# A change to a kernel

A Trainium2 kernel in raw Bass. Each change is traced through the code before it is run; then its result is given, and at the end why.

## The inputs

From the reference program:

~~~python
kernel_name = 'mk_early_fusion_embed_d1_tok_img1024_r4_a88a71'
~~~

The reference program's inputs, by name, type and shape:

~~~text
x: float32 [8, 64, 256, 4]
x_txt: int32 [8, 128]
L0_tok_Wq_w: float32 [64, 64]
L0_tok_Wq_b: float32 [64]
L0_tok_Wk_w: float32 [64, 64]
L0_tok_Wk_b: float32 [64]
L0_tok_Wv_w: float32 [64, 64]
L0_tok_Wv_b: float32 [64]
L0_tok_w_bias: float32 [256, 256]
L0_tok_out_w: float32 [256, 256]
L0_tok_out_b: float32 [256]
L0_tok_ln_g: float32 [256]
L0_tok_ln_b: float32 [256]
L0_tok_local_mask: bool [256, 256]
L0_txt_W_E: float32 [50257, 256]
L0_attn_Wq: float32 [256, 256]
L0_attn_bq: float32 [256]
L0_attn_Wk: float32 [256, 256]
L0_attn_bk: float32 [256]
L0_attn_Wv: float32 [256, 256]
L0_attn_bv: float32 [256]
L0_attn_Wo: float32 [256, 256]
L0_attn_bo: float32 [256]
L0_attn_emb_rel_k: float32 [1, 9, 16]
L0_attn_emb_rel_v: float32 [1, 9, 16]
L0_ffn_Wg: float32 [8, 256, 256]
L0_ffn_Wu: float32 [8, 256, 256]
L0_ffn_Wd: float32 [8, 256, 256]
L0_ffn_Wr: float32 [256, 8]
L0_ffn_temperature: float32 [1]
~~~

## The kernel

This version passes the check below. Parts that the changes do not touch are left out, as marked.

~~~python
from contextlib import ExitStack
import numpy as np
import concourse.bass as bass
from concourse import mybir
F32 = mybir.dt.float32
F32R = mybir.dt.float32r
BF16 = mybir.dt.bfloat16
I32 = mybir.dt.int32
U8 = mybir.dt.uint8
ALU = mybir.AluOpType
ACT = mybir.ActivationFunctionType
AX = mybir.AxisListType.X
P = 128
NB = 8
F, L, H = 64, 256, 4
E = H * F
KT = E // P
TXT = 128
T = L + TXT
TT = T // P
IT = L // P
AH, AD = 16, 16
WIN = 4
NJ = 2 * WIN + 1
NE = 8
FI = 256
FT = FI // P
SLOTS = 6
G8 = P // AD
NEG = 2
Q_PART = [0, 0, 1, 0, 2, 1]
K_PART = [0, 1, 0, 2, 0, 1]
BL = 64
BS = 32
WD_ = BL + 2 * WIN
ROW = WD_ * AH
BT = P
WB = BT + 2 * WIN
ROWB = WB * AH
RJ = NJ * AH
HH = AH // KT
HJ = NJ * HH
BPITCH = BL * ROW + BL * AH
LEAD = 8192
BAND = LEAD + (T // BL) * BPITCH + 8192
PAD = WIN
TP = T + 2 * PAD
GRP = 4
PTS = 6
VC = AD + 1
EPS = 1e-5
ITEMS = AH * TT // 2
WINS = P // BL
N_LOADS = (9, 4, 10 + 3 + NJ)
N_ZERO = 6
LAST_ROWS = 8
N_CONSTS = 11
N_BIAS_ROWS = 3
FILL_MIX = [("residual", 0), ("mix_in", 0), ("turn_x2", 0), ("mix_sums", 0), ("router", 1),
            ("mix_out", 0), ("router_zone", 1), ("mix_norm", 1), ("router_rank", 2),
            ("norm_stats", 2), ("router_pick", 1), ("turn_norm", 2), ("project_qk", 0),
            ("project_rel", 1), ("project_v", 15)]
FILL_MAXIMA = [0, 0, 1] * 8
WEIGHTS_MAXIMA, WEIGHTS_ATTEND = (10, 18), (2, 12)
VALUE_TILES = (2, 0, 1)
FILL_NEGATE = 3
FILL_OUT = [("turn_outputs", 3), ("turn_attn", 6), ("turn_weights", 1), ("rel_values", 1)]
R_DIST = 4
ZONE_LO = float(np.float32(0.5 - np.log(4.0 / 3.0)))
ZONE_HI = 0.5
CENTER = float(np.float32(1.0 / np.e))
class Signal:
    def __init__(self, sem, n, unit=1, first=0):
        self.sem, self.n, self.unit, self.first = sem, n, unit, first
    def at(self, b, k):
        return b * (self.n * self.unit) + k * self.unit + self.first
def fusion_block(nc, a, out):
    ctx = ExitStack()
    def sb(name, shape, dt=F32):
        return ctx.enter_context(nc.sbuf_tensor(name, shape, dt))
    def ps(name, shape, dt=F32):
        return ctx.enter_context(nc.psum_tensor(name, shape, dt))
    def sem(name):
        return ctx.enter_context(nc.semaphore(name))
    def sig(name, n, unit=1, first=0):
        return Signal(sem(name), n, unit, first)
    with ctx:
# ... lines 88 to 90 left out
        earlier = sb("earlier", [P, NE, NE])
# ... lines 92 to 110 left out
        wu_hi = sb("wu_hi", [P, NE, KT, FI], F32R)
        wu_lo = sb("wu_lo", [P, NE, KT, FI], F32R)
# ... lines 113 to 120 left out
        hid = sb("hid", [P, TT, E])
        q_st = sb("q_st", [P, AH, T], BF16)
        k_st = sb("k_st", [P, AH, T], BF16)
        v_one = sb("v_one", [P, TT, AH, VC])
        bands = sb("bands", [P, TT, WD_, AH])
        maxima_sb = sb("maxima", [P, TT, AH])
        neg_max = sb("neg_max", [AH // 2, 2, T], BF16)
        o_sb = sb("o_sb", [P, AH // GRP, T])
        res = sb("res", [P, TT, E])
        x2_hi = sb("x2_hi", [P, KT, T], F32R)
        x2_lo = sb("x2_lo", [P, KT, T], F32R)
        wgt = sb("wgt", [P, TT, NE])
        silu = sb("silu", [P, T])
        hT = sb("hT", [P, 3, T])
        stat = sb("stat", [P, TT, 6])
        mv = sb("mv", [P, TT, 2])
        rstd = sb("rstd", [P, TT])
        eps = sb("eps", [P, 1])
        neg_half = sb("neg_half", [P, 1])
        root_e = sb("root_e", [P, 1])
        one = sb("one", [P, 1])
        spare = sb("spare", [P, 4])
        ZF = 8192
        Z = sb("scratch", [P, ZF])
        def zone(start, *dims, rows=P):
            n = int(np.prod(dims))
            v = Z[0:rows, start:start + n]
            names = "abcd"[:len(dims)]
            if len(dims) > 1:
                v = v.rearrange(f"p ({' '.join(names)}) -> p {' '.join(names)}",
                                **{c: d for c, d in zip(names[1:], dims[1:])})
            return v
# ... lines 153 to 176 left out
        BAND_AT = ZF - TT * ROWB // 2
        band_t = Z[:, BAND_AT:ZF].bitcast(BF16).rearrange("p (i w h) -> p i w h", i=TT, h=AH)
        band_h = Z[:, 0:TT * ROWB // 2].bitcast(BF16).rearrange("p (i h w) -> p i h w", i=TT, h=AH)
        S = ps("S", [P, 8, 512])
        O, G, U = S[:, 3], S[:, 6], S[:, 7]
        D = S[:, 4:6]
        REL_BANKS = (O, S[:, 2])
        d_parts = nc.dram_tensor("d_parts", [6, P, KT, T], BF16, kind="Internal").ap()
        d_zero = nc.dram_tensor("d_zero", [2, AH, T], BF16, kind="Internal").ap()
        d_bias = nc.dram_tensor("d_bias", [2, P, KT], F32, kind="Internal").ap()
        d_emb = nc.dram_tensor("d_emb", [AD, NJ], F32, kind="Internal").ap()
        d_neg = nc.dram_tensor("d_neg", [2, 2, AH // 2, T], BF16, kind="Internal").ap()
        d_band_t = nc.dram_tensor("d_band_t", [T * ROWB], BF16, kind="Internal").ap()
        d_band_s = nc.dram_tensor("d_band_s", [BAND], F32, kind="Internal").ap()
        d_band_w = nc.dram_tensor("d_band_w", [BAND], F32, kind="Internal").ap()
        def dram(t, offset, *dims):
            return bass.AP(tensor=t.tensor, offset=offset, ap=[list(d) for d in dims])
# ... lines 194 to 230 left out
        win_done = sig("win_done", WINS * AH // 2)
# ... lines 232 to 238 left out
        att_dve = sig("att_dve", 2 * TT + 2 * KT)
        at_pe, at_act = sig("at_pe", 2), sig("at_act", 2)
        wo_pe = sig("wo_pe", TT)
        hid_bo = sig("hid_bo", 1)
        res_ready = sig("res_ready", TT)
        ln3 = sig("ln3", 3 * TT)
        x2_pe, x2_hi_done, x2_lo_done = sig("x2_pe", 2), sig("x2_hi_done", 2), sig("x2_lo_done", 2)
        r_pe = sig("r_pe", 1)
        r_act = sig("r_act", 3)
        R_STEPS = 24
        r_dve = sig("r_dve", R_STEPS)
        gate_pe, up_pe = sig("gate_pe", NE * FT), sig("up_pe", NE * FT)
        silu_done = sig("silu_done", NE * FT)
        h_done = sig("h_done", NE * FT)
        down_pe = sig("down_pe", 2 * NE)
        acc_done = sig("acc_done", NE * TT, first=1)
        stored = sig("stored", 1, 16, first=16)
        units = [("gate", 0), ("up", 0), ("gate", 1), ("up", 1)]
        for e in range(NE):
            if e + 1 < NE:
                units += [("gate", 2 * e + 2), ("up", 2 * e + 2)]
            units += [("down", e, 0), ("down", e, 1)]
            if e + 1 < NE:
                units += [("gate", 2 * e + 3), ("up", 2 * e + 3)]
        after = {"up": "hidden", "down": "accumulate"}
        def tiles_of(n):
            h = 2 * (n // 3)
            return (((h, 0), (h, 1)), ((h, 2), (h + 1, 2)), ((h + 1, 0), (h + 1, 1)))[n % 3]
# ... lines 267 to 271 left out
            def flush():
                while late:
                    steps.append(late.pop(0))
            def fill(n):
                for _ in range(min(n, len(left))):
                    unit = left.pop(0)
                    flush()
                    if owed and unit[0] == "down" and unit[2]:
                        steps.append(owed.pop())
                    steps.append(unit)
                    if unit[0] in after:
                        late.append((after[unit[0]],) + unit[1:])
                        seen[unit[0]] += 1
# ... lines 285 to 341 left out
        LATE_STEPS = ("residual", "turn_x2", "router", "router_zone", "router_rank", "router_pick",
                      "gate", "up", "down", "hidden", "accumulate", "store")
        def rounds(engine, parts):
            def do(step, b, f):
                part = parts.get(step[0])
                if part is not None:
                    part(f if step[0] in LATE_STEPS else b, *step[1:])
            for s in schedule(True, False):
                do(s, 0, None)
            with engine.Fori(1, NB - 1) as b:
                for s in schedule(True, True):
                    do(s, b, b - 1)
            for s in schedule(True, True, False):
                do(s, NB - 1, NB - 2)
            for s in schedule(False, True):
                do(s, None, NB - 1)
        def acc_of(parts):
            return TT * (parts // 2) + 2 * (parts % 2)
        def expert_half(n):
            return slice(n % 2 * NE // 2, (n % 2 + 1) * NE // 2)
        def later(b):
            return not isinstance(b, int) or b > 0
# ... lines 364 to 398 left out
            def load(g):
                assert len(groups[g]) == N_LOADS[g]
                with nc.allow_non_contiguous_dma(reason="small bias and embedding columns, once"):
                    for n, (dst, src) in enumerate(groups[g]):
                        if g == 0 and n == N_LOADS[0] - N_BIAS_ROWS:
                            sp.wait_ge(rows_zero, 4)
                        sp.dma_start(dst, src).then_inc(loaded[g], 16)
# ... lines 406 to 411 left out
            def load_x(b):
                sp.dma_start(x_in[0:F, :, :], a["x"][b]).then_inc(x_loaded.sem, 16)
                sp.dma_start(txt_idx[:], a["txt_t"][b]).then_inc(idx_loaded.sem, 16)
            def fetch(b):
                sp.wait_ge(mix_pe.sem, mix_pe.at(b, 7))
                sp.wait_ge(txt_loaded.sem, txt_loaded.at(b, 1))
                load_x(b + 1)
# ... lines 419 to 442 left out
            def load_experts(n, name, done):
                sp.dma_start(w_d[:, expert_half(n)], a[name][expert_half(n)].rearrange(
                    "e (k p) n -> p e k n", p=P)).then_inc(done, 16)
            def more_weights(b, n):
                sp.wait_ge(gu_low, n + 1)
                if n < 2:
                    load_experts(n, "L0_ffn_Wu", gu_loaded[2 + n])
                else:
                    load_experts(n, "L0_ffn_Wd", wd_loaded)
# ... lines 452 to 454 left out
                def part_out(n, done, k, out):
                    sp.wait_ge(done.sem, done.at(b, k))
                    sp.dma_start(d_parts[n], parts[n]
                                 ).then_inc(out.sem, 16)
                def stack(st, base, order):
                    for n in range(SLOTS):
                        sp.dma_start(
                            st[NEG + n:P:G8].rearrange("p h t -> p (h t)"),
                            d_parts[base + order[n]].rearrange("(d g) m t -> d (g m t)", d=AD)
                        ).then_inc(stacked.sem, 16)
# ... lines 465 to 505 left out
            def negate(b, half, seen):
                sp.wait_ge(neg_act.sem, neg_act.at(b, half + 1))
                sp.wait_ge(neg_dve.sem, neg_dve.at(b, half + 1))
                sp.dma_start(d_neg[half].rearrange("i h t -> h i t"), neg_max[:]
                             ).then_inc(neg_out.sem, 16)
                sp.wait_ge(neg_out.sem, neg_out.at(b, half + 1))
                sp.dma_start(q_st[0:NEG, half * AH // 2:(half + 1) * AH // 2], d_neg[half]
                             ).then_inc(neg_in[half].sem, 16)
# ... lines 514 to 529 left out
            def store(f):
                sp.wait_ge(acc_done.sem, acc_done.at(f, NE * TT))
                sp.dma_start(out[f].rearrange("(i p) e -> p i e", p=P), out_st).then_inc(stored.sem, 16)
# ... lines 533 to 537 left out
        def _(pe):
            def turn(dst, src, rows=P):
                return pe.transpose(dst, src, ident[0:rows, 0:rows])
# ... lines 541 to 590 left out
            def turned(src, ready, steps, done, b, bank=0):
                pe.wait_ge(ready.sem, ready.at(b, steps))
                for k in range(KT):
                    for i in range(TT):
                        last = turn(S[:, bank + k, i * P:(i + 1) * P], src[:, i, k * P:(k + 1) * P])
                    last.then_inc(done.sem, 1)
            def turn_norm(b):
                turned(xn, ln2, 3 * TT, xt_pe, b)
            banks = [S[:, 2], S[:, 0], S[:, 1], O]
            def project_qk(b):
                if not later(b):
                    pe.wait_ge(loaded[2], 16 * N_LOADS[2])
                    pe.wait_ge(consts, N_CONSTS)
                pe.wait_ge(xt_act.sem, xt_act.at(b, 2))
                for n, (w, m) in enumerate([(w_q, 0), (w_q, 1), (w_k, 0), (w_k, 1)]):
                    for k in range(KT):
                        mm = pe.matmul(banks[n][:, 0:T], w[:, k, m * P:(m + 1) * P], xn_t[:, k, :],
                                       start=(k == 0), stop=(k == KT - 1))
                    mm.then_inc(proj_pe.sem, 1)
            def project_rel(b):
                for i, copied in enumerate((2, 2, 4)):
                    pe.wait_ge(proj_act.sem, proj_act.at(b, copied))
                    for m in range(KT):
                        mm = pe.matmul(banks[i][:, 0:RJ], qf[:, m, i * P:(i + 1) * P],
                                       rel_k[:, m].rearrange("p j h -> p (j h)"),
                                       start=(m == 0), stop=(m == KT - 1))
                    mm.then_inc(proj_pe.sem, 1)
            def project_v(b):
                for i in range(TT):
                    pe.wait_ge(proj_act.sem, proj_act.at(b, (5, 7, 8)[i]))
                    for k in range(KT):
                        mm = pe.matmul(banks[(3 + i) % 4][:, 0:E], xn_t[:, k, i * P:(i + 1) * P],
                                       w_v[:, k, :], start=(k == 0), stop=(k == KT - 1))
                    mm.then_inc(proj_pe.sem, 1)
# ... lines 625 to 650 left out
            def weights_ready(b):
                pe.wait_ge(wd_loaded, 2 * 16)
                pe.wait_ge(gu_high, 4)
                pe.wait_ge(gu_low, 4)
            def negate(b, half, seen):
                pe.wait_ge(max_done.sem, max_done.at(b, (half + 1) * ITEMS // 2))
                if seen["down"]:
                    pe.wait_ge(acc_done.sem, acc_done.at(b - 1, acc_of(seen["down"])))
                if half:
                    pe.wait_ge(neg_dve.sem, neg_dve.at(b, half))
                for i in range(TT):
                    last = turn(S[0:AH // 2, 5, i * P:(i + 1) * P],
                                maxima_sb[:, i, half * AH // 2:(half + 1) * AH // 2])
                last.then_inc(neg_pe.sem, 1)
            def negated(b, half):
                pe.wait_ge(neg_dve.sem, neg_dve.at(b, half + 1))
# ... lines 667 to 697 left out
            def turn_outputs(b):
                pe.wait_ge(o_copied.sem, o_copied.at(b, AH // GRP))
                for i in range(TT):
                    for g in range(AH // GRP):
                        last = turn(S[:, i, g * P:(g + 1) * P], o_sb[:, g, i * P:(i + 1) * P])
                    last.then_inc(ot_pe.sem, 1)
            def turn_attn(b):
                turned(attn, att_dve, 2 * TT, at_pe, b)
            def turn_weights(b):
                for g in range(KT):
                    pe.wait_ge(att_dve.sem, att_dve.at(b, 2 * TT + g + 1))
                    for i in range(TT):
                        last = turn(REL_BANKS[g][0:HJ, i * P:(i + 1) * P], rel_p[:, i, g])
                    last.then_inc(rw_pe.sem, 1)
            def rel_values(b):
                pe.wait_ge(at_act.sem, at_act.at(b, KT))
                for g in range(KT):
                    pe.wait_ge(rw_act.sem, rw_act.at(b, g + 1))
                    pe.matmul(S[:, g, 0:T], rel_v[:].rearrange("p h d -> p (h d)"), rwt[:, g],
                              start=True, stop=True).then_inc(or_pe.sem, 1)
            def residual(b):
                pe.wait_ge(att_dve.sem, att_dve.at(b, 2 * TT + 2 * KT))
                pe.wait_ge(acc_done.sem, acc_done.at(b - 1, NE * TT))
                for i in range(TT):
                    dst = D[:, i // 2, (i % 2) * E:(i % 2 + 1) * E]
                    for k in range(KT):
                        mm = pe.matmul(dst, attn_t[:, k, i * P:(i + 1) * P], w_o[:, k, :],
                                       start=(k == 0), stop=(k == KT - 1))
                    mm.then_inc(wo_pe.sem, 1)
            def turn_x2(b):
                turned(xn2, ln3, 3 * TT, x2_pe, b, 6)
            def router(b):
                pe.wait_ge(x2_hi_done.sem, x2_hi_done.at(b, 2))
                pe.wait_ge(x2_lo_done.sem, x2_lo_done.at(b, 2))
                pe.wait_ge(res_ready.sem, res_ready.at(b, TT))
                for i in range(TT):
                    n = 0
                    for xs, ws in ((x2_hi, wr_hi), (x2_hi, wr_lo), (x2_lo, wr_hi)):
                        for k in range(KT):
                            mm = pe.matmul(S[:, 5, i * NE:(i + 1) * NE], xs[:, k, i * P:(i + 1) * P],
                                           ws[:, k, :], start=(n == 0), stop=(n == 3 * KT - 1))
                            n += 1
                mm.then_inc(r_pe.sem, 1)
            def hidden_tile(f, n, dst, hi, lo, done, free):
                e, m = n // FT, n % FT
                if n:
                    pe.wait_ge(free.sem, free.at(f, n))
                j = 0
                for ws, xs in ((hi, x2_hi), (hi, x2_lo), (lo, x2_hi)):
                    for k in range(KT):
                        mm = pe.matmul(dst[:, 0:T], ws[:, e, k, m * P:(m + 1) * P], xs[:, k, :],
                                       start=(j == 0), stop=(j == 3 * KT - 1))
                        j += 1
                mm.then_inc(done.sem, 1)
            def gate(f, n):
                hidden_tile(f, n, G, wg_hi, wg_lo, gate_pe, silu_done)
            def up(f, n):
                hidden_tile(f, n, U, wu_hi, wu_lo, up_pe, h_done)
            def down(f, e, part):
                if part == 0:
                    pe.wait_ge(h_done.sem, h_done.at(f, FT * (e + 1)))
                    if e == 0:
                        pe.wait_ge(r_act.sem, r_act.at(f, 1))
                if e:
                    pe.wait_ge(acc_done.sem, acc_done.at(f, acc_of(2 * e - 1 + part)))
                for i in ((0, 1), (2,))[part]:
                    for m in range(FT):
                        mm = pe.matmul(D[:, i // 2, (i % 2) * E:(i % 2 + 1) * E],
                                       hT[:, (FT * e + m) % 3, i * P:(i + 1) * P], w_d[:, e, m, :],
                                       start=(m == 0), stop=(m == FT - 1))
                mm.then_inc(down_pe.sem, 1)
            rounds(pe, {"mix_in": mix_in, "mix_sums": mix_sums, "mix_out": mix_out,
                        "turn_norm": turn_norm, "project_qk": project_qk, "project_rel": project_rel,
# ... lines 771 to 776 left out
        def _(act):
            act.wait_ge(wb_masked, 1)
            nc.scalar.activation(zone(1024, IT, L), zone(0, IT, L), ACT.Exp).then_inc(ew_exp, 1)
            act.wait_ge(ew_turned, IT)
            nc.scalar.activation(ew_t[:], S[:, 0:IT, 0:L], ACT.Copy).then_inc(ew_ready, 1)
            def mix_in(b):
                for i in range(IT):
                    act.wait_ge(mix_pe.sem, mix_pe.at(b, i + 1))
                    nc.scalar.activation(ek[:, i].rearrange("p (h d) -> p h d", h=H),
                                         S[:, i].rearrange("p (h c) -> p h c", h=H)[:, :, 0:F],
                                         ACT.Exp).then_inc(mix_act.sem, 1)
                act.wait_ge(mix_pe.sem, mix_pe.at(b, 3))
                nc.scalar.activation(eq, S[:, 2].rearrange("p (m t) -> p m t", m=KT), ACT.Exp,
                                     scale=-1.0).then_inc(mix_act.sem, 1)
            def prepare(b):
                act.wait_ge(loaded[2], 16 * N_LOADS[2])
                nc.scalar.activation(bq4[:], bq4[:], ACT.Copy, scale=AD ** -0.5).then_inc(consts, 1)
                nc.scalar.activation(wr_hi[:], w_r[:], ACT.Copy).then_inc(wr_high, 1)
            def turn_norm(b):
                if not later(b):
                    act.wait_ge(consts, N_CONSTS)
                for k in range(KT):
                    act.wait_ge(xt_pe.sem, xt_pe.at(b, k + 1))
                    nc.scalar.activation(xn_t[:, k], S[:, k, 0:T], ACT.Copy).then_inc(xt_act.sem, 1)
            banks = [S[:, 2], S[:, 0], S[:, 1], O]
            def project_qk(b):
                for n in range(4):
                    act.wait_ge(proj_pe.sem, proj_pe.at(b, n + 1))
                    dst, bias, scale = (qf, bq4, AD ** -0.5) if n < 2 else (kf, bk1, 1.0)
                    nc.scalar.activation(dst[:, n % 2], banks[n][:, 0:T], ACT.Identity,
                                         bias=bias[:, n % 2:n % 2 + 1], scale=scale
                                         ).then_inc(proj_act.sem, 1)
                    if n % 2:
                        act.wait_ge(proj_act.sem, proj_act.at(b, (2, 5)[n // 2]))
                        nc.scalar.activation(parts[n // 2 * 3], (qf, kf)[n // 2], ACT.Copy
                                             ).then_inc(proj_act.sem, 1)
            def project_rel(b):
                for i in range(TT):
                    act.wait_ge(proj_pe.sem, proj_pe.at(b, 5 + i))
                    nc.scalar.activation(rel_log[:, i], banks[i][:, 0:RJ], ACT.Copy
                                         ).then_inc(proj_act.sem, 1)
                act.wait_ge(proj_act.sem, proj_act.at(b, 9))
                nc.scalar.activation(rel_log_b, rel_log, ACT.Copy).then_inc(proj_act.sem, 1)
            def maxima(b, n):
                if n == 0:
                    act.wait_ge(band_t_in.sem, band_t_in.at(b, 1))
                pair = n // 3 + 1
                if n % 3 == 0 and pair < AH // 2:
                    heads = slice(2 * pair, 2 * pair + 2)
                    nc.scalar.activation(band_h[:, :, heads], band_t[:, :, :, heads].rearrange("p i w h -> p i h w"),
                                         ACT.Copy).then_inc(band_turned.sem, 1)
            def negate(b, half, seen):
                act.wait_ge(neg_pe.sem, neg_pe.at(b, half + 1))
                if half:
                    act.wait_ge(neg_out.sem, neg_out.at(b, 1))
                elif later(b):
                    act.wait_ge(neg_out.sem, neg_out.at(b - 1, 2))
                nc.scalar.activation(neg_max[:, 0], S[0:AH // 2, 5, 0:T], ACT.Copy, scale=-1.0
                                     ).then_inc(neg_act.sem, 1)
            def attend(b, n, seen):
                act.wait_ge(sc_add.sem, sc_add.at(b, WINS * (n + 1)))
                (h, i), (h2, _) = tiles_of(n)
                if h >= PTS and n % 3 == 0:
                    act.wait_ge(pv_done.sem, pv_done.at(b, (h - PTS) // GRP + 1))
                    act.wait_ge(win_done.sem, win_done.at(b, WINS * ((h - PTS) // 2 + 1)))
                s0 = h % PTS
                dst = p_t[:, s0:s0 + 2, i, :] if h2 > h else p_t[:, s0, 0:2, :]
                c0 = 2 * (n % 3)
                nc.scalar.activation(dst, S[:, c0:c0 + 2, PAD:PAD + T], ACT.Exp).then_inc(exp_done.sem, 1)
            def copy(b, g):
                act.wait_ge(pv_done.sem, pv_done.at(b, g + 1))
                nc.scalar.activation(o_sb[:, g], S[:, 6 + g % 2, 0:T], ACT.Copy).then_inc(o_copied.sem, 1)
            def turn_weights(b):
                for g in range(KT):
                    act.wait_ge(rw_pe.sem, rw_pe.at(b, g + 1))
                    nc.scalar.activation(rwt[:, g], REL_BANKS[g][0:HJ, 0:T], ACT.Copy).then_inc(rw_act.sem, 1)
            def turn_attn(b):
                for k in range(KT):
                    act.wait_ge(at_pe.sem, at_pe.at(b, k + 1))
                    nc.scalar.activation(attn_t[:, k], S[:, k, 0:T], ACT.Copy).then_inc(at_act.sem, 1)
            def turn_x2(b):
                for k in range(KT):
                    act.wait_ge(x2_pe.sem, x2_pe.at(b, k + 1))
                    nc.scalar.activation(x2_hi[:, k], S[:, 6 + k, 0:T], ACT.Copy).then_inc(x2_hi_done.sem, 1)
            def router(b):
                act.wait_ge(r_pe.sem, r_pe.at(b, 1))
                act.wait_ge(stored.sem, stored.at(b - 1, 1))
                nc.scalar.activation(rt[0], S[:, 5, 0:TT * NE].rearrange("p (i e) -> p i e", i=TT),
                                     ACT.Exp, scale=neg_temp[:]).then_inc(r_act.sem, 1)
                act.wait_ge(r_dve.sem, r_dve.at(b, R_DIST))
                nc.scalar.activation(rt[4], rt[3], ACT.Exp, scale=-1.0 / 0.1).then_inc(r_act.sem, 1)
                nc.scalar.activation(rt[5], rt[3], ACT.Exp, scale=-1.0 / 0.3).then_inc(r_act.sem, 1)
            def gate(f, n):
                act.wait_ge(gate_pe.sem, gate_pe.at(f, n + 1))
                if n:
                    act.wait_ge(h_done.sem, h_done.at(f, n))
                nc.scalar.activation(silu[:], G[:, 0:T], ACT.Silu).then_inc(silu_done.sem, 1)
            rounds(act, {"mix_in": mix_in, "prepare": prepare, "turn_norm": turn_norm,
                         "project_qk": project_qk, "project_rel": project_rel, "maxima": maxima,
                         "negate": negate, "attend": attend, "copy": copy, "turn_weights": turn_weights,
                         "turn_attn": turn_attn, "turn_x2": turn_x2, "router": router, "gate": gate})
        @block.vector
        def _(dve):
            for part in (wkv, wq_t, resid, x_in):
                dve.memset(part[F:P], 0.0).then_inc(rows_zero, 1)
            dve.wait_ge(rows_zero, 4)
            dve.memset(x_in[F:F + 1], 1.0).then_inc(ones_ready, 1)
            dve.memset(bands[:], 0.0).then_inc(zero_ready, 1)
            dve.memset(spare[:, 2:3], 0.0).then_inc(stored.sem, 16)
            dve.memset(spare[:, 3:4], 0.0).then_inc(acc_done.sem, 1)
            dve.wait_ge(loaded[0], 16 * N_LOADS[0])
            dve.tensor_copy(zone(1024, IT, L), Z[:, 512:640].bitcast(U8).rearrange("p (i s) -> p i s", i=IT)
                            ).then_inc(mask_float, 1)
# ... lines 890 to 896 left out
            def stats(b, sg, k, src, tiles):
                for i in range(tiles):
                    dve.bn_stats(stat[:, i], src(i)).then_inc(sg.sem, 1)
                dve.wait_ge(sg.sem, sg.at(b, k + tiles))
                dve.memset(spare[:, 0:1], 0.0)
                for i in range(tiles):
                    dve.bn_aggr(mv[:, i], stat[:, i]).then_inc(sg.sem, 1)
            def norm(b, sg, rooted, src, dst, tiles):
                dve.wait_ge(rooted.sem, rooted.at(b, 2))
                for i in range(tiles):
                    dve.tensor_scalar(dst(i), src(i), mv[:, i, 0:1], rstd[:, i:i + 1], ALU.subtract,
                                      ALU.mult).then_inc(sg.sem, 1)
            def mix_in(b):
                for i in range(IT):
                    dve.wait_ge(mix_act.sem, mix_act.at(b, i + 1))
                    dve.tensor_tensor(ekv[:, i].rearrange("p (h d) -> p h d", h=H),
                                      ek[:, i].rearrange("p (h d) -> p h d", h=H),
                                      S[:, i].rearrange("p (h c) -> p h c", h=H)[:, :, F:2 * F],
                                      ALU.mult).then_inc(mix_dve.sem, 1)
            def mix_sums(b):
                dve.wait_ge(mix_act.sem, mix_act.at(b, 3))
                dve.wait_ge(mix_pe.sem, mix_pe.at(b, 4))
                dve.scalar_tensor_tensor(dd.rearrange("p m t -> p (m t)"), eq.rearrange("p m t -> p (m t)"),
                                         1.0, O[:, 0:KT * L], ALU.add, ALU.mult).then_inc(mix_dve.sem, 1)
                dve.wait_ge(mix_dve.sem, mix_dve.at(b, 3))
                dve.reciprocal(dd, dd).then_inc(mix_dve.sem, 1)
                dve.wait_ge(mix_pe.sem, mix_pe.at(b, 5))
                dve.wait_ge(mix_dve.sem, mix_dve.at(b, 4))
                dve.tensor_tensor(y_t.rearrange("p m t -> p (m t)"), S[:, 0, 0:KT * L],
                                  dd.rearrange("p m t -> p (m t)"), ALU.mult).then_inc(mix_dve.sem, 1)
            def mixed(i):
                return S[:, 1, i * E:(i + 1) * E]
            def mix_out(b):
                dve.wait_ge(mix_pe.sem, mix_pe.at(b, 7))
                stats(b, mix_dve, 5, mixed, IT)
            def mix_norm(b):
                norm(b, mix_dve, mix_root, mixed, lambda i: hid[:, i], IT)
# ... lines 934 to 962 left out
            def norm_stats(b):
                dve.wait_ge(hid_ready.sem, hid_ready.at(b, 5))
                stats(b, ln2, 0, lambda i: hid[:, i], TT)
            def turn_norm(b):
                norm(b, ln2, ln2_root, lambda i: hid[:, i], lambda i: xn[:, i], TT)
            banks = [O, S[:, 2], S[:, 0]]
            def project_qk(b):
                for n, (src, p3) in enumerate(((qf, parts[0:3]), (kf, parts[3:6]))):
                    k = 3 * n
                    dve.wait_ge(proj_act.sem, proj_act.at(b, (3, 6)[n]))
                    if n:
                        dve.wait_ge(split.sem, split.at(b, k))
                    dve.tensor_tensor(rest, src, p3[0], ALU.subtract).then_inc(split.sem, 1)
                    dve.wait_ge(split.sem, split.at(b, k + 1))
                    dve.tensor_copy(p3[1], rest).then_inc(split.sem, 1)
                    dve.wait_ge(split.sem, split.at(b, k + 2))
                    dve.tensor_tensor(p3[2], rest, p3[1], ALU.subtract).then_inc(split.sem, 1)
            def project_v(b):
                for i in range(TT):
                    dve.wait_ge(proj_pe.sem, proj_pe.at(b, 8 + i))
                    dve.tensor_tensor(v_one[:, i, :, 0:AD],
                                      banks[i][:, 0:E].rearrange("p (h d) -> p h d", h=AH),
                                      bv_all[:].rearrange("p (h d) -> p h d", h=AH), ALU.add
                                      ).then_inc(v_done.sem, 1)
            def maxima(b, n):
                if n == 0:
                    dve.wait_ge(band_t_in.sem, band_t_in.at(b, 1))
                    dve.tensor_copy(band_h[:, :, 0:2], band_t[:, :, :, 0:2].rearrange("p i w h -> p i h w")
                                    ).then_inc(band_first.sem, 1)
                dve.wait_ge(max_pe.sem, max_pe.at(b, n + 1))
                (h, i), (h2, _) = tiles_of(n)
                dst = maxima_sb[:, i, h:h + 2] if h2 > h else maxima_sb[:, 0:2, h]
                c0 = 2 * (n % 2)
                dve.tensor_reduce(dst, S[:, c0:c0 + 2, PAD:PAD + T], AX, ALU.max).then_inc(max_done.sem, 1)
            def negate(b, half, seen):
                dve.wait_ge(neg_act.sem, neg_act.at(b, half + 1))
                dve.scalar_tensor_tensor(neg_max[:, 1], S[0:AH // 2, 5, 0:T], -1.0, neg_max[:, 0],
                                         ALU.mult, ALU.subtract).then_inc(neg_dve.sem, 1)
# ... lines 1001 to 1013 left out
            def turn_outputs(b):
                dve.wait_ge(win_done.sem, win_done.at(b, WINS * 6))
                for i in range(TT):
                    dve.wait_ge(ot_pe.sem, ot_pe.at(b, i + 1))
                    heads = S[:, i].rearrange("p (h d) -> p h d", h=AH)
                    dve.reciprocal(rden[:, i], heads[:, :, AD]).then_inc(att_dve.sem, 1)
                    dve.wait_ge(att_dve.sem, att_dve.at(b, 2 * i + 1))
                    dve.tensor_tensor(attn[:, i].rearrange("p (h d) -> p h d", h=AH), heads[:, :, 0:AD],
                                      rden[:, i].unsqueeze(2).broadcast_to([P, AH, AD]), ALU.mult
                                      ).then_inc(att_dve.sem, 1)
            def turn_weights(b):
                dve.wait_ge(relw_in.sem, relw_in.at(b, TT))
                by_j = rel_w.rearrange("p i (j h) -> p i j h", j=NJ)
                for g in range(KT):
                    heads = slice(g * HH, (g + 1) * HH)
                    dve.tensor_tensor(rel_p[:, :, g].rearrange("p i (j h) -> p i j h", j=NJ), by_j[:, :, :, heads],
                                      rden[:, :, heads].unsqueeze(2).broadcast_to([P, TT, NJ, HH]), ALU.mult
                                      ).then_inc(att_dve.sem, 1)
            def rel_values(b):
                for k in range(KT):
                    dve.wait_ge(at_act.sem, at_act.at(b, k + 1))
                    dve.wait_ge(or_pe.sem, or_pe.at(b, k + 1))
                    dve.tensor_tensor(attn_t[:, k], S[:, k, 0:T], attn_t[:, k], ALU.add).then_inc(att_dve.sem, 1)
            def residual(b):
                dve.wait_ge(hid_bo.sem, hid_bo.at(b, 1))
                for i in range(TT):
                    dve.wait_ge(wo_pe.sem, wo_pe.at(b, max(i + 1, 2)))
                    src = D[:, i // 2, (i % 2) * E:(i % 2 + 1) * E]
                    dve.tensor_tensor(res[:, i], src, hid[:, i], ALU.add).then_inc(res_ready.sem, 1)
                dve.wait_ge(res_ready.sem, res_ready.at(b, TT))
                stats(b, ln3, 0, lambda i: res[:, i], TT)
            def turn_x2(b):
                norm(b, ln3, ln3_root, lambda i: res[:, i], lambda i: xn2[:, i], TT)
                for k in range(KT):
                    dve.wait_ge(x2_hi_done.sem, x2_hi_done.at(b, k + 1))
                    dve.tensor_tensor(x2_lo[:, k], S[:, 6 + k, 0:T], x2_hi[:, k].bitcast(F32), ALU.subtract
                                      ).then_inc(x2_lo_done.sem, 1)
            def stepper(b, k):
                def step(ins):
                    k[0] += 1
                    ins.then_inc(r_dve.sem, 1)
                    dve.wait_ge(r_dve.sem, r_dve.at(b, k[0]))
                return step
            ex, inh, zone_, dist, w, fb, rank, fbw = rt[0:8]
            def router(b):
                k = [0]
                step = stepper(b, k)
                dve.wait_ge(r_act.sem, r_act.at(b, 1))
                step(dve.tensor_scalar(inh, ex, 1.0, None, ALU.add))
                step(dve.reciprocal(inh, inh))
                step(dve.tensor_scalar(dist, inh, CENTER, None, ALU.subtract))
                step(dve.scalar_tensor_tensor(dist, dist, -1.0, dist, ALU.mult, ALU.max))
                assert k[0] == R_DIST
                step(dve.tensor_scalar(zone_, inh, ZONE_HI, None, ALU.is_le))
                step(dve.scalar_tensor_tensor(zone_, inh, ZONE_LO, zone_, ALU.is_ge, ALU.mult))
            def each(x):
                return x.unsqueeze(2).broadcast_to([P, TT, NE])
            def router_zone(b):
                step = stepper(b, [R_DIST + 2])
                dve.wait_ge(r_act.sem, r_act.at(b, 3))
                step(dve.tensor_tensor(w, w, zone_, ALU.mult))
                step(dve.tensor_reduce(rsum, w, AX, ALU.add))
                step(dve.tensor_scalar(rsum, rsum, 1e-8, None, ALU.is_lt))
            def router_rank(b):
                step = stepper(b, [R_DIST + 5])
                other = fb.unsqueeze(2).broadcast_to([P, TT, NE, NE])
                own = fb.unsqueeze(3).broadcast_to([P, TT, NE, NE])
                low = earlier[:].unsqueeze(1).broadcast_to([P, TT, NE, NE])
                step(dve.tensor_tensor(rpair, other, own, ALU.is_equal))
                step(dve.tensor_tensor(rpair, rpair, low, ALU.mult))
                step(dve.tensor_tensor(rpair2, other, own, ALU.is_gt))
                step(dve.tensor_tensor(rpair, rpair, rpair2, ALU.add))
                step(dve.tensor_reduce(rank, rpair, AX, ALU.add))
# ... lines 1087 to 1089 left out
                step(dve.scalar_tensor_tensor(fbw, rank, 2.0, fb, ALU.is_lt, ALU.mult))
                step(dve.tensor_reduce(rt[8][:, :, 0], fbw, AX, ALU.add))
                step(dve.tensor_scalar(rt[8][:, :, 0], rt[8][:, :, 0], 1e-8, None, ALU.max))
                step(dve.reciprocal(rt[8][:, :, 0], rt[8][:, :, 0]))
                step(dve.tensor_tensor(fbw, fbw, each(rt[8][:, :, 0]), ALU.mult))
                dve.memset(spare[:, 0:1], 0.0)
                step(dve.copy_predicated(w, each(rsum.bitcast(I32)), fbw))
                step(dve.tensor_reduce(rt[8][:, :, 1], w, AX, ALU.add))
                step(dve.tensor_scalar(rt[8][:, :, 1], rt[8][:, :, 1], 1e-8, None, ALU.max))
                step(dve.reciprocal(rt[8][:, :, 1], rt[8][:, :, 1]))
                step(dve.tensor_tensor(wgt[:], w, each(rt[8][:, :, 1]), ALU.mult))
                assert k[0] == R_STEPS
            def hidden(f, n):
                dve.wait_ge(silu_done.sem, silu_done.at(f, n + 1))
                dve.wait_ge(up_pe.sem, up_pe.at(f, n + 1))
                if n >= 3:
                    dve.wait_ge(down_pe.sem, down_pe.at(f, 2 * ((n - 3) // FT + 1)))
                dve.tensor_tensor(hT[:, n % 3], silu[:], U[:, 0:T], ALU.mult).then_inc(h_done.sem, 1)
            def accumulate(f, e, part):
                dve.wait_ge(down_pe.sem, down_pe.at(f, 2 * e + part + 1))
                if e and part == 0:
                    dve.wait_ge(acc_done.sem, acc_done.at(f, TT * e))
                last = e == NE - 1
                if last and part == 0 and not (isinstance(f, int) and f == NB - 1):
                    dve.wait_ge(win_done.sem, win_done.at(f + 1, WINS * 6))
                    dve.wait_ge(pv_done.sem, pv_done.at(f + 1, AH // GRP))
                for i in ((0, 1), (2,))[part]:
                    dve.scalar_tensor_tensor((out_st if last else res)[:, i], D[:, i // 2, (i % 2) * E:(i % 2 + 1) * E],
                                             wgt[:, i, e:e + 1], res[:, i], ALU.mult, ALU.add
                                             ).then_inc(acc_done.sem, 1)
            rounds(dve, {"mix_in": mix_in, "mix_sums": mix_sums, "mix_out": mix_out, "mix_norm": mix_norm,
                         "prepare": prepare, "norm_stats": norm_stats, "turn_norm": turn_norm,
                         "project_qk": project_qk, "project_v": project_v, "maxima": maxima,
                         "negate": negate, "attend": attend, "turn_outputs": turn_outputs,
                         "turn_weights": turn_weights, "rel_values": rel_values, "residual": residual,
                         "turn_x2": turn_x2, "router": router, "router_zone": router_zone,
                         "router_rank": router_rank, "router_pick": router_pick,
                         "hidden": hidden, "accumulate": accumulate})
        @block.gpsimd
        def _(pool):
            for n, (dst, value) in enumerate(((one, 1.0), (eps, EPS), (neg_half, -0.5),
                                              (root_e, float(E) ** 0.5))):
                nc.gpsimd.memset(dst[:], value).then_inc(pool_consts, 1)
            nc.gpsimd.memset(v_one[:], 1.0).then_inc(pool_consts, 1)
            pool.wait_ge(pool_consts, 5)
            nc.gpsimd.memset(k_st[:], 0.0).then_inc(pool_consts, 1)
            nc.gpsimd.memset(q_st[:], 0.0).then_inc(pool_consts, 1)
            pool.wait_ge(pool_consts, 7)
            nc.gpsimd.memset(k_st[0:NEG], 1.0).then_inc(pool_consts, 1)
            pool.wait_ge(pool_consts, 8)
            def root(b, stats, steps, done, tiles):
                pool.wait_ge(stats.sem, stats.at(b, steps))
                nc.gpsimd.tensor_tensor(rstd[:, 0:tiles], mv[:, 0:tiles, 1], eps[:].broadcast_to([P, tiles]),
                                        ALU.add).then_inc(done.sem, 1)
                pool.wait_ge(done.sem, done.at(b, 1))
                nc.gpsimd.tensor_tensor(rstd[:, 0:tiles], rstd[:, 0:tiles],
                                        neg_half[:].broadcast_to([P, tiles]), ALU.pow
                                        ).then_inc(done.sem, 1)
            def mix_in(b):
                pool.wait_ge(idx_loaded.sem, idx_loaded.at(b, 1))
                if later(b):
                    pool.wait_ge(hid_ready.sem, hid_ready.at(b - 1, 5))
                nc.gpsimd.tensor_tensor(spare[:, 1:2], one[:], one[:], ALU.mult)
                pool.indirect_dma_start(txt_row[:], None, a["L0_txt_W_E"],
                                        bass.IndirectOffsetOnAxis(ap=txt_idx[:, 0:1], axis=0)
                                        ).then_inc(txt_loaded.sem, 16)
            def mix_sums(b):
                pool.wait_ge(txt_loaded.sem, txt_loaded.at(b, 1))
                if later(b):
                    pool.wait_ge(res_ready.sem, res_ready.at(b - 1, TT))
                nc.gpsimd.tensor_tensor(hid[:, IT], txt_row[:], root_e[:].broadcast_to([P, E]), ALU.mult
                                        ).then_inc(hid_ready.sem, 1)
            def mix_out(b):
                root(b, mix_dve, 5 + 2 * IT, mix_root, IT)
            def mix_norm(b):
                if not later(b):
                    pool.wait_ge(loaded[1], 16 * N_LOADS[1])
                for i in range(IT):
                    pool.wait_ge(mix_dve.sem, mix_dve.at(b, 5 + 2 * IT + 1 + i))
                    nc.gpsimd.tensor_tensor(hid[:, i], hid[:, i], ln_g[:], ALU.mult).then_inc(hid_ready.sem, 1)
                    pool.wait_ge(hid_ready.sem, hid_ready.at(b, 2 + 2 * i))
                    nc.gpsimd.tensor_tensor(hid[:, i], hid[:, i], ln_b[:], ALU.add).then_inc(hid_ready.sem, 1)
            def norm_stats(b):
                root(b, ln2, 2 * TT, ln2_root, TT)
            def project_rel(b):
                if not later(b):
                    pool.wait_ge(loaded[2], 16 * N_LOADS[2])
                pool.wait_ge(ln2.sem, ln2.at(b, 3 * TT))
                nc.gpsimd.tensor_tensor(hid[:], hid[:], bo_all[:].unsqueeze(1).broadcast_to([P, TT, E]),
                                        ALU.add).then_inc(hid_bo.sem, 1)
            def weights(b):
                for n in range(4):
                    hi, lo = ((wg_hi, wg_lo), (wu_hi, wu_lo))[n // 2]
                    half = expert_half(n)
                    pool.wait_ge(gu_loaded[n], 16)
                    nc.gpsimd.tensor_tensor(hi[:, half], w_d[:, half], one[:].unsqueeze(2).unsqueeze(3).broadcast_to(
                        [P, NE // 2, KT, FI]), ALU.mult).then_inc(gu_high, 1)
                    pool.wait_ge(gu_high, n + 1)
                    nc.gpsimd.tensor_tensor(lo[:, half], w_d[:, half],
                                            hi[:, half].bitcast(F32), ALU.subtract).then_inc(gu_low, 1)
                pool.wait_ge(gu_low, 4)
            def attend(b, n, seen):
                if n % 3 < 2:
                    return
                pair = n // 3
                pool.wait_ge(exp_done.sem, exp_done.at(b, n + 1))
                if n == 2 and not later(b):
                    for m, at in enumerate((0, PAD + T)):
                        pads = bass.AP(tensor=Z, offset=at, ap=[[ZF, P], [TP, PTS * TT], [1, PAD]])
                        nc.gpsimd.memset(pads, 0.0).then_inc(pool_consts, 1)
                    pool.wait_ge(pool_consts, 10)
                for c in range(P // BL):
                    rows = slice(c * BL, (c + 1) * BL)
                    if c or pair:
                        pool.wait_ge(win_done.sem, win_done.at(b, WINS * pair + c))
                    else:
                        pool.wait_ge(hid_bo.sem, hid_bo.at(b, 1))
                    slot = 2 * pair % PTS
                    win = bass.AP(tensor=Z, offset=Z[rows].offset + slot * TT * TP + PAD + c * BL - WIN,
                                  ap=[[Z[rows].ap[0][0], BL], [TT * TP, 2], [TP + P, TT], [1, WD_]])
                    nc.gpsimd.tensor_tensor(
                        bands[rows, :, :, 2 * pair:2 * pair + 2].rearrange("p i w h -> p h i w"), win,
                        one[rows].unsqueeze(2).unsqueeze(3).broadcast_to([BL, 2, TT, WD_]), ALU.mult
                    ).then_inc(win_done.sem, 1)
            def residual(b):
                root(b, ln3, 2 * TT, ln3_root, TT)
            rounds(pool, {"mix_in": mix_in, "mix_sums": mix_sums, "mix_out": mix_out,
                          "mix_norm": mix_norm, "norm_stats": norm_stats, "project_rel": project_rel,
                          "weights": weights, "attend": attend, "residual": residual})
_NAMES = ["x", "L0_tok_w_bias", "L0_tok_Wk_b", "L0_tok_Wv_b", "L0_tok_Wq_b", "L0_tok_out_w", "L0_tok_out_b",
          "L0_tok_ln_g", "L0_tok_ln_b", "L0_txt_W_E", "L0_attn_Wq", "L0_attn_bq", "L0_attn_Wk", "L0_attn_bk",
          "L0_attn_Wv", "L0_attn_bv", "L0_attn_Wo", "L0_attn_bo", "L0_attn_emb_rel_k", "L0_attn_emb_rel_v",
          "L0_ffn_Wg", "L0_ffn_Wu", "L0_ffn_Wd", "L0_ffn_Wr", "L0_ffn_temperature"]
def kernel(**inputs):
    import concourse.bacc as bacc
    from concourse.bass_utils import run_bass_kernel_spmd
    data = {n: np.ascontiguousarray(inputs[n]) for n in _NAMES}
    data["tok_wk_t"] = np.ascontiguousarray(np.asarray(inputs["L0_tok_Wk_w"]).T)
    data["tok_wv_t"] = np.ascontiguousarray(np.asarray(inputs["L0_tok_Wv_w"]).T)
    data["tok_wq_t"] = np.ascontiguousarray(np.asarray(inputs["L0_tok_Wq_w"]).T)
    data["txt_t"] = np.ascontiguousarray(inputs["x_txt"]).reshape(NB, TXT, 1)
# ... lines 1231 to 1233 left out
    data["head_of_row"] = (row[:, None, None] // AD + (P // AD) * np.arange(KT)[None, :, None]
                           == np.arange(AH)[None, None, :]).astype(np.float32)
# ... lines 1236 to 1240 left out
    for name, array in data.items():
        arrays[f"in_{name}"] = array
        aps[name] = nc.dram_tensor(f"in_{name}", array.shape, mybir.dt.from_np(array.dtype),
                                   kind="ExternalInput").ap()
    out = nc.dram_tensor("out_0", (NB, T, E), F32, kind="ExternalOutput").ap()
# ... lines 1246 to 1248 left out
~~~

## The check

Each version is built for the chip and then run in the instruction-level simulator with its race detector on. The run must end, and the outputs must be finite and agree with the reference within bounds. A version can fail by a data race, a semaphore race, a deadlock, NaN or inf, wrong values, a read of memory that it has not written, or a refusal by the build. The simulator fills memory that was never written with NaN and refuses most reads of bytes that still belong to an earlier tile.

## Change 1, to the kernel above

~~~diff
--- before.py
+++ after.py
@@ -59,8 +59,8 @@
 FILL_MIX = [("residual", 0), ("mix_in", 0), ("turn_x2", 0), ("mix_sums", 0), ("router", 1),
             ("mix_out", 0), ("router_zone", 1), ("mix_norm", 1), ("router_rank", 2),
             ("norm_stats", 2), ("router_pick", 1), ("turn_norm", 2), ("project_qk", 0),
-            ("project_rel", 1), ("project_v", 15)]
-FILL_MAXIMA = [0, 0, 1] * 8
+            ("project_rel", 1), ("project_v", 13)]
+FILL_MAXIMA = [0, 1, 0, 0, 1, 1] * 3 + [0, 1, 0, 0, 0, 0]
 WEIGHTS_MAXIMA, WEIGHTS_ATTEND = (10, 18), (2, 12)
 VALUE_TILES = (2, 0, 1)
 FILL_NEGATE = 3
@@ -130,7 +130,7 @@
         x2_hi = sb("x2_hi", [P, KT, T], F32R)
         x2_lo = sb("x2_lo", [P, KT, T], F32R)
         wgt = sb("wgt", [P, TT, NE])
-        silu = sb("silu", [P, T])
+        silu, up_sb = sb("silu", [P, T]), sb("up_sb", [P, T])
         hT = sb("hT", [P, 3, T])
         stat = sb("stat", [P, TT, 6])
         mv = sb("mv", [P, TT, 2])
@@ -248,7 +248,7 @@
         R_STEPS = 24
         r_dve = sig("r_dve", R_STEPS)
         gate_pe, up_pe = sig("gate_pe", NE * FT), sig("up_pe", NE * FT)
-        silu_done = sig("silu_done", NE * FT)
+        silu_done, up_copied = sig("silu_done", NE * FT), sig("up_copied", NE * FT)
         h_done = sig("h_done", NE * FT)
         down_pe = sig("down_pe", 2 * NE)
         acc_done = sig("acc_done", NE * TT, first=1)
@@ -752,7 +752,7 @@
             def gate(f, n):
                 hidden_tile(f, n, G, wg_hi, wg_lo, gate_pe, silu_done)
             def up(f, n):
-                hidden_tile(f, n, U, wu_hi, wu_lo, up_pe, h_done)
+                hidden_tile(f, n, U, wu_hi, wu_lo, up_pe, up_copied)
             def down(f, e, part):
                 if part == 0:
                     pe.wait_ge(h_done.sem, h_done.at(f, FT * (e + 1)))
@@ -871,10 +871,15 @@
                 if n:
                     act.wait_ge(h_done.sem, h_done.at(f, n))
                 nc.scalar.activation(silu[:], G[:, 0:T], ACT.Silu).then_inc(silu_done.sem, 1)
+            def hidden(f, n):
+                act.wait_ge(up_pe.sem, up_pe.at(f, n + 1))
+                if n:
+                    act.wait_ge(h_done.sem, h_done.at(f, n))
+                nc.scalar.activation(up_sb[:], U[:, 0:T], ACT.Copy).then_inc(up_copied.sem, 1)
             rounds(act, {"mix_in": mix_in, "prepare": prepare, "turn_norm": turn_norm,
                          "project_qk": project_qk, "project_rel": project_rel, "maxima": maxima,
                          "negate": negate, "attend": attend, "copy": copy, "turn_weights": turn_weights,
-                         "turn_attn": turn_attn, "turn_x2": turn_x2, "router": router, "gate": gate})
+                         "turn_attn": turn_attn, "turn_x2": turn_x2, "router": router, "gate": gate, "hidden": hidden})
         @block.vector
         def _(dve):
             for part in (wkv, wq_t, resid, x_in):
@@ -1099,12 +1104,6 @@
                 step(dve.reciprocal(rt[8][:, :, 1], rt[8][:, :, 1]))
                 step(dve.tensor_tensor(wgt[:], w, each(rt[8][:, :, 1]), ALU.mult))
                 assert k[0] == R_STEPS
-            def hidden(f, n):
-                dve.wait_ge(silu_done.sem, silu_done.at(f, n + 1))
-                dve.wait_ge(up_pe.sem, up_pe.at(f, n + 1))
-                if n >= 3:
-                    dve.wait_ge(down_pe.sem, down_pe.at(f, 2 * ((n - 3) // FT + 1)))
-                dve.tensor_tensor(hT[:, n % 3], silu[:], U[:, 0:T], ALU.mult).then_inc(h_done.sem, 1)
             def accumulate(f, e, part):
                 dve.wait_ge(down_pe.sem, down_pe.at(f, 2 * e + part + 1))
                 if e and part == 0:
@@ -1124,7 +1123,7 @@
                          "turn_weights": turn_weights, "rel_values": rel_values, "residual": residual,
                          "turn_x2": turn_x2, "router": router, "router_zone": router_zone,
                          "router_rank": router_rank, "router_pick": router_pick,
-                         "hidden": hidden, "accumulate": accumulate})
+                         "accumulate": accumulate})
         @block.gpsimd
         def _(pool):
             for n, (dst, value) in enumerate(((one, 1.0), (eps, EPS), (neg_half, -0.5),
@@ -1213,9 +1212,15 @@
                     ).then_inc(win_done.sem, 1)
             def residual(b):
                 root(b, ln3, 2 * TT, ln3_root, TT)
+            def hidden(f, n):
+                pool.wait_ge(silu_done.sem, silu_done.at(f, n + 1))
+                pool.wait_ge(up_copied.sem, up_copied.at(f, n + 1))
+                if n >= 3:
+                    pool.wait_ge(down_pe.sem, down_pe.at(f, 2 * ((n - 3) // FT + 1)))
+                nc.gpsimd.tensor_tensor(hT[:, n % 3], silu[:], up_sb[:], ALU.mult).then_inc(h_done.sem, 1)
             rounds(pool, {"mix_in": mix_in, "mix_sums": mix_sums, "mix_out": mix_out,
                           "mix_norm": mix_norm, "norm_stats": norm_stats, "project_rel": project_rel,
-                          "weights": weights, "attend": attend, "residual": residual})
+                          "weights": weights, "attend": attend, "residual": residual, "hidden": hidden})
 _NAMES = ["x", "L0_tok_w_bias", "L0_tok_Wk_b", "L0_tok_Wv_b", "L0_tok_Wq_b", "L0_tok_out_w", "L0_tok_out_b",
           "L0_tok_ln_g", "L0_tok_ln_b", "L0_txt_W_E", "L0_attn_Wq", "L0_attn_bq", "L0_attn_Wk", "L0_attn_bk",
           "L0_attn_Wv", "L0_attn_bv", "L0_attn_Wo", "L0_attn_bo", "L0_attn_emb_rel_k", "L0_attn_emb_rel_v",
~~~

### Trace

1. Hunks in order.
- `FILL_MIX` `project_v` 15 → 13; `FILL_MAXIMA` goes from `[0,0,1]*8` to a new list: expert units move into the maxima phase (banks 4 to 7).
- New SBUF tensor `up_sb` [128, 384] fp32.
- New signal `up_copied`, 16 per batch.
- PE `up`: the `free` signal for bank 7 (`U`) becomes `up_copied` instead of `h_done`.
- ACT gains `hidden`: copies `U[:, 0:T]` to `up_sb`, waits on `up_pe` and `h_done`, increments `up_copied`.
- DVE loses `hidden` and its waits on `silu_done`, `up_pe`, `down_pe`.
- Pool gains `hidden`: `hT[:, n % 3] = silu * up_sb`, increments `h_done`.

2. Fill counts. `units` holds 4 + 7·6 + 2 = 48 entries. Old: `FILL_MIX` sums to 10 + 15 = 25, `FILL_MAXIMA` to 8. New: 23, and 3·3 + 1 = 10 over 18 + 6 = 24 entries = `ITEMS`. Both give 33 by the end of maxima, so the unit position at `FILL_NEGATE` (3) and `FILL_OUT` (11) is unchanged. These constants give 47; the 48th unit falls to lines of `schedule` that are left out, and the diff does not alter that remainder.

3. Which units move? Expert e's block starts at index 4 + 6e. Index 22 is gate 8, 23 is up 8, 24 and 25 are down(3,0) and down(3,1). Old mixing fill ended on index 24; new ends on 22. The ten maxima units are 23 to 32: up 8, down 3 (twice), gate 9, up 9, gate 10, up 10, down 4 (twice), gate 11. The old maxima phase held 25 to 32, already gates, ups and downs. DVE `maxima` reads `S[:, c0:c0 + 2]` with `c0 = 2 * (n % 2)`, banks 0 to 3; expert units write banks 4 to 7. The sets are disjoint. PE `maxima` is left out.

4. Legality and space. Pool's operands `hT`, `silu`, `up_sb` are all fp32 in SBUF; the Trainium skill ("PSUM — Partial Sum Buffer") bars GpSimd from PSUM, and none is touched. ACT reads PSUM and writes SBUF, which is allowed. `up_sb` adds 384·4 = 1536 bytes per partition; several allocations are left out, so no total can be formed.

5. Bank 7 inside a batch. n = 0: PE writes `U` with no `free` wait, `up_pe` reaches 16f + 1, ACT waits for that and copies. n = 1: `pe.wait_ge(free.sem, free.at(f, n))` needs `up_copied` = 16f + 1, the end of copy 0. n = 8: 16f + 8. n = 15: 16f + 15. ACT is now the only reader of `U`, so each overwrite follows its read. Step order is gate n, up n, hidden n (flushed before the next unit), gate n+1; every wait names an earlier step, so no cycle forms.

6. `up_sb` and `silu`. Copy n (n ≥ 1) waits `h_done.at(f, n)`, the end of Pool's read n−1; `gate` carries the same wait for `silu`. Pool's read waits `silu_done` and `up_copied` at n + 1, so `up_sb` is written before its first read. For n = 0 of batch f+1 neither ACT write waits on `h_done`. Is Pool's read 15 of batch f finished? PE `down(f, 7, 0)` waited `h_done.at(f, 16)`; gate 0 and up 0 of f+1 come later on PE, and ACT waits on their `gate_pe`/`up_pe`. Closed through PE.

7. `hT` ring. Hidden 3 overwrites slot 0 after `down_pe.at(f, 2)`; hidden 15 writes slot 0 after `down_pe.at(f, 14)`, and down 6 reads slots 12 % 3 = 0 and 1. For n < 3 of the next batch, `up_copied` follows `up_pe`, which follows down(f, 7) on PE, where matmuls complete in program order (the Trainium skill, "TensorE: Matmul & The Clock Gate"). `down` still waits `h_done.at(f, FT * (e + 1))`. Closed.

8. Other users of banks 6 and 7. PE `turn_x2` writes both; it follows `down(f−1, 7, 0)` and its `h_done` wait, hence Pool's hidden 15, `up_copied` and `silu_done`. Up 0 follows PE `router`, which waits `x2_lo_done.at(b, 2)`. ACT `copy` reads `S[:, 6 + g % 2]`, so the value matmuls also write these banks; PE `values` is left out, and whether a wait there names `h_done` is not visible. `h_done` still implies that `U` was read. In the reverse direction, ups in `FILL_OUT` follow `pe.wait_ge(o_copied.sem, …AH // GRP)`. Nothing new in the printed lines.

9. Waits lost with DVE `hidden`. DVE no longer waits on `up_pe` and `silu_done`. Which DVE access leaned on them? `accumulate` has its own `down_pe` wait, and the router steps have `r_act` and `r_dve`. PE also loses something: an `h_done` wait used to carry all earlier DVE work. Bank 4/5 overwrites by `down` keep `acc_done.at(f, acc_of(2e − 1 + part))`: e = 1, part 0 gives acc_of(1) = 2, the two reads of bank 4; part 1 gives acc_of(2) = 3, the read of bank 5. For e = 0, part 0, bank 4 was last read by DVE `residual`, covered by `res_ready.at(b, TT)` in PE `router`, and bank 5 by ACT, covered by `r_act.at(f, 1)`.

10. Bank 5 around `negate`. DVE `negate` reads `S[0:8, 5, 0:T]`. Among the next PE writers are the half-1 transposes (`neg_dve.at(b, half)`) and a down with part 1. The three negate-fill units are 33 to 35 (up 11, gate 12, up 12), followed by down(5,0) and down(5,1). `fill` puts `owed.pop()` ahead of any part-1 down, and `negated` waits `neg_dve.at(b, half + 1)`. PE `negate` waits `acc_done` for `seen["down"]`, a count taken from the schedule, so it follows the shifted fill. These waits are explicit and do not pass through `h_done`.

11. Mixing and projection banks. PE `project_qk` waits `xt_act.at(b, 2)`, which follows `xt_pe` and `ln2` at 3·TT, so DVE's reads of banks 1 and 3 in the mixing steps are complete. DVE `project_v` reads banks 3, 2, 0; the first PE `maxima` overwrites banks 0 and 1, and its waits are left out. Up 8 formerly waited on `h_done` from DVE after those reads; that link is gone, and whether `v_done` is waited there is not printed. Round 0 has no expert units, so it cannot have depended on that link.

12. Neighbours on Pool and ACT. Pool `hidden` shares no tensor with `root`, `mix_norm`, `project_rel` or `attend`, and increments only `h_done`. Consecutive hiddens are chained through `up_copied`, which waits `h_done`, so the Q7 cross-core warning is met. ACT's new copy on bank 7 meets no DVE access: `x2_lo` reads ended before `router`. `up_copied` has one incrementer, 16 per batch, matching `sig("up_copied", NE * FT)`.

13. Weighing. No fault follows from the printed lines. Possible ones, in order of meeting: SBUF space for 1536 more bytes, then a race through a lost DVE link in unprinted `maxima` or `values`. The riskiest new access is the up matmul overwriting bank 7 under ACT's copy, closed by `pe.wait_ge(free.sem, free.at(f, n))` on `up_copied`. The version should pass.

Verdict before the run: it passes the check (chance of passing: 70 in 100).

### Result

The version failed with a data race.

~~~text
RaceCondition: Serialization hazard (Pool instruction with Q7 core 0 reading SBUF partitions 64-79 then Pool instruction with Q7 core 4 reading SBUF partitions 64-79): the earlier instruction is Pool instruction #94 and engine Pool is only synchronized with Pool instructions through #93 when the current instruction issues; two Q7 cores both reading, or both writing, the same 16 SBUF partitions at the same time can corrupt data and hang the Pool engine (seen on trn2 hardware). Make the Pool engine wait for the earlier instruction's completion before it issues the current one.
Earlier instruction:
I-5204 :  PL TensorTensor wait:S[win_done]>=R[Pool_tmp_5201] out=[dt.float32@bands_set+221198:[[3456, 64], [1, 2], [16, 216]]] in=[dt.float32@scratch_set+526704:[[8192, 64], [1176, 2], [520, 3], [1, 72]], dt.float32@one_set+64:[[1, 64], [0, 2], [0, 3], [0, 72]]] op=AluOpType.mult  update:S[win_done]++1
Current instruction:
I-5210 :  PL TensorTensor wait:S[down_pe]>=R[Pool_tmp_5103] out=[dt.float32@hT_set+384:[[1152, 128], [1, 384]]] in=[dt.float32@silu_set:[[384, 128], [1, 384]], dt.float32@up_sb_set:[[384, 128], [1, 384]]] op=AluOpType.mult  update:S[h_done]++1
~~~

## Trying a fix

Instruction #94 is a band copy of Pool `attend` with c = 1. Its output offset 221198 is 64·3456 + 14, so pair = 7, the last one. It starts at partition 64, so Q7 core 0 reads partitions 64-79. The current instruction, the change's new Pool `hidden`, spans 128 partitions from 0, so core 4 reads them. Its `hT` offset 384 is slot 1, likely n = 13 in `FILL_OUT`. The loop's `win_done` wait before c = 1 reaches #93 only; `silu_done`, `up_copied` and `down_pe` do not name #94. Step 12 checked only hidden against hidden. A repair must make Pool wait for the c = 1 copy. A wait at the end of `attend` knows the count, whereas `hidden` does not know the pair. In the reverse order, c = 1 already waits for c = 0, issued after any hidden.

~~~diff
--- before.py
+++ after.py
@@ -1211,4 +1211,5 @@
                         one[rows].unsqueeze(2).unsqueeze(3).broadcast_to([BL, 2, TT, WD_]), ALU.mult
                     ).then_inc(win_done.sem, 1)
+                pool.wait_ge(win_done.sem, win_done.at(b, WINS * (pair + 1)))
             def residual(b):
                 root(b, ln3, 2 * TT, ln3_root, TT)
~~~

After pair 7 the added wait asks for 16 increments of the batch, all from copies already issued, so Pool is synchronized through #94 before `hidden` and cannot wait on a later step. Each next `win_done` increment is issued after the wait, so the counts stay sound. The remaining risk is a second race through a DVE link that the change removed, in the left-out PE `maxima` or `values`. The printed waits close the other paths, so passing is the likelier end. Chance of passing: 82 in 100.

The patched version passed the check.

The run confirms that ordering the c = 1 copy of `attend` before the next Pool instruction ends the race; the patched version was not run on a chip. The patch cures the fault and gives up only overlap of later Pool work with that copy. For pairs before the last, the next pair's c = 0 wait already asked for the same count. The cause says step 12 "checked only hidden against hidden", but that step also compared tensors with `attend`.

## Why change 1 failed

The rule comes from the message: two Q7 cores must not both read, or both write, the same 16 partitions at once, whatever the tensor.

The passing kernel ran `hidden` on DVE, so no Pool instruction stood there. Pool's next one was likely `root` in `residual`, behind `ln3`; part of that chain is unprinted. DVE `turn_outputs` waits only for `WINS * 6` = 12.

The message reports corruption and hangs on trn2.

The trace in hindsight. Step 12 rested on "Pool `hidden` shares no tensor with `root`, `mix_norm`, `project_rel` or `attend`". It assumed that Pool neighbours conflict only through shared tensors. The printed `bands[rows, …]` and `one[rows]` show an op starting at partition 64, and no wait of `hidden` reaches its `win_done` count of 16.

Step 2 miscounted. `FILL_MIX` is 11 + 15 = 26, then 24, giving 34 units by the end of maxima and 34 + 3 + 11 = 48, so no unit is left over. Steps 3 and 10 shift by one:
- The mixing fill ends on index 23 (up 8), formerly 25, so up 8 does not move into maxima.
- Maxima holds 24 to 33.
- The negate fill holds gate 12, up 12 and down(5,0).

Step 11's remark on up 8 does not depend on the count. Up 8 is a unit of the mixing fill before and after the change, and the printed lines do not show that its `h_done` wait followed the reads of `project_v`.

Step 13's "No fault follows from the printed lines" falls with step 12, and the access it called riskiest was not the one that failed. Its other suspicions were SBUF space and the lost DVE link. The patched version keeps `up_sb` and those same waits, and neither fault appeared in the simulator.

To carry over. When work moves onto Pool, compare the partition range of each neighbouring Pool instruction, not only its tensors. The cores are counted from the operand's start partition, so two instructions that start at different partitions, such as 0 and 64, can put different cores on the same 16 partitions. If both read them, or both write them, check that the later instruction is issued only after a wait that implies the earlier one's completion or an explicit drain, whichever of the two is new.
